# A change to a kernel

A Trainium2 kernel in Tile for eight cores. Each change is traced through the code before it is run; then its result is given, and at the end why.

## The inputs

From the reference program:

~~~python
kernel_name = 'mk_flamingo_gated_d1_seqx_r4_ba1ed9'
~~~

The reference program's inputs, by name, type and shape, before any split over the cores:

~~~text
x: bfloat16 [4, 512, 512]
fside_BxS2xS2_0: bfloat16 [4, 512, 512]
ctx_1024: bfloat16 [4, 512, 256]
g_xattn: bfloat16 [1]
g_ffn: bfloat16 [1]
L0_ffn_gate_w: bfloat16 [16, 512]
L0_ffn_gate_b: bfloat16 [16]
L0_ffn_w1_shared: bfloat16 [512, 352]
L0_ffn_w2_shared: bfloat16 [352, 512]
L0_ffn_w3_shared: bfloat16 [512, 352]
L0_ffn_w1_routed: bfloat16 [16, 512, 352]
L0_ffn_w2_routed: bfloat16 [16, 352, 512]
L0_ffn_w3_routed: bfloat16 [16, 512, 352]
~~~

## The kernel

This version passes the check below. Parts that the changes do not touch are left out, as marked.

~~~python
from concourse import mybir
import concourse.bass as bass
from concourse import dve_ops
from concourse.libnrt import PhysicalAddress, get_dma_mask_from_physical
from concourse.replica_groups import logical_to_physical_core_id
from concourse.masks import make_identity, make_upper_triangular
F32 = mybir.dt.float32
BF16 = mybir.dt.bfloat16
FP16 = mybir.dt.float16
I16 = mybir.dt.int16
I32 = mybir.dt.int32
ALU = mybir.AluOpType
ACTF = mybir.ActivationFunctionType
AX = mybir.AxisListType
EPSQ = 1e-6
QMAX = 127.0
RND = 1536.0
NRES = 10
# ... lines 19 to 34 stand in the diff
    out = outs[0]
# ... lines 36 to 42 stand in the diff
        tc.sbuf_pool(name="keep", bufs=1) as kp,
# ... lines 44 to 56 stand in the diff
        gwr = cp.tile([16, 512], BF16, name="gwr")
        SP.dma_start(gwr[:], ins["L0_ffn_gate_w"][:, :])
        gb = cp.tile([128, 16], BF16, name="gb")
        SP.dma_start(gb[:], ins["L0_ffn_gate_b"][None, :].to_broadcast([128, 16]))
        W1, W3, W2 = [], [], []
        pair = [None]
        def load_expert(pool, e):
            if e == 0:
                s1, s3, s2 = (ins[f"L0_ffn_w{i}_shared"][:, :] for i in (1, 3, 2))
            else:
                s1, s3, s2 = (ins[f"L0_ffn_w{i}_routed"][e - 1] for i in (1, 3, 2))
            if 1 <= e <= 4:
                if e % 2:
                    pair[0] = pool.tile([128, 2, 2, 4, H], BF16, name=f"wpair{e // 2}", tag=f"wpair{e // 2}")
                w1, w3 = pair[0][:, (e - 1) % 2, 0], pair[0][:, (e - 1) % 2, 1]
            else:
                w1 = pool.tile([128, 4, H], BF16, name=f"w1_{e}")
                w3 = pool.tile([128, 4, H], BF16, name=f"w3_{e}")
            w2 = pool.tile([128, 3, 512], BF16, name=f"w2_{e}")
            SP.dma_start(w1[:], s1.rearrange("(k p) h -> p k h", p=128))
            SP.dma_start(w3[:], s3.rearrange("(k p) h -> p k h", p=128))
            SP.dma_start(w2[:, 0:2, :], s2[0:256, :].rearrange("(k p) d -> p k d", p=128))
            G.memset(w2[0:32, 2, :], 0.0)
            SP.dma_start(w2[32:128, 2, :], s2[256:352, :])
            W1.append(w1)
            W3.append(w3)
            W2.append(w2)
        for e in range(NRES):
            load_expert(wp, e)
        idf = cp.tile([128, 128], F32, name="idf")
        make_identity(nc, idf[:])
        idb = cp.tile([128, 128], BF16, name="idb")
        idh = cp.tile([128, 128], FP16, name="idh")
        G.tensor_copy(idh[:], idf[:])
        G.tensor_copy(idb[:], idf[:])
        iop = cp.tile([128, 1024], FP16, name="iop")
        io1 = cp.tile([128, 256], BF16, name="io1")
        tri = cp.tile([128, 128], BF16, name="tri")
        oneb = cp.tile([128, 128], BF16, name="oneb")
        G.memset(oneb[:], 1.0)
        make_upper_triangular(nc, tri[:], val=1.0, diag=False)
        G.iota(iop[:], [[1, 1024]], base=1, channel_multiplier=0, allow_small_or_imprecise_dtypes=True)
        G.iota(io1[:], [[1, 256]], base=1, channel_multiplier=0, allow_small_or_imprecise_dtypes=True)
        hlf = cp.tile([128, 4], F32, name="hlf")
        G.memset(hlf[:, 0:2], 0.5)
        G.memset(hlf[:, 2:4], -0.5)
        ones = cp.tile([128, 128], FP16, name="ones")
        G.memset(ones[:], 1.0)
        epsc = cp.tile([128, 1], F32, name="epsc")
        V.memset(epsc[:], 1e-5)
        tg = cp.tile([128, 2], F32, name="tg")
        x1 = kp.tile([128, 2, 512], F32, name="x1")
        x2 = kp.tile([128, 2, 512], BF16, name="x2")
        x2T = kp.tile([128, 4, 256], BF16, name="x2T")
        r1k = kp.tile([128, 2, 16], F32, name="r1k")
        cnt = kp.tile([128, 3, 16], I32, name="cnt")
        sc = kp.tile([128, 2, 16], F32, name="sc")
        mk = kp.tile([128, 2, 16], BF16, name="mk")
# ... lines 115 to 319 stand in the diff
            V.memset(t8[:, :, 4:8], -3e38)
# ... lines 321 to 352 stand in the diff
            tc.sbuf_pool(name="m1", bufs=2, reuse_waits="tile") as mp,
            tc.psum_pool(name="ph", bufs=1, reuse_waits="tile") as pp,
            tc.manual_schedule(engines={PE_, ACT_, DVE_}),
        ):
            for e in range(NRES, NE + 1):
                load_expert(wp2, e)
            yT = mp.tile([128, 4, YW], BF16, name="yT", bufs=1)
            C = mp.tile([128, 8, 256], BF16, name="C", bufs=1)
            def bank2(tag, shape=(128, 4, 256), dt=F32):
                return pp.tile(list(shape), dt, name=tag, tag=tag, bufs=1)
            P, X, HC, HH, H1, H3 = {}, {}, {}, {}, {}, {}
            def onehot(e):
                P[e] = mp.tile([128, 2, 256], BF16, name="P", bufs=3)
                for j in range(2):
                    V.tensor_scalar(P[e][:, j, :], io1[:], r1k[:, j, e:e + 1], None, ALU.is_equal)
            def up_half(wt, moving, tag, wrap=lambda ap: ap):
                h = bank2(tag)
                for c, o in enumerate(CO):
                    for k in range(4):
                        T.matmul(wrap(h[:, c, :]), wt[:, k, o:o + 128], wrap(moving[:, k, :]), start=(k == 0), stop=(k == 3))
                return h
            sm = {n: mp.tile(s, d, name=n, bufs=1) for n, s, d in (
                ("off", [128, 16], F32), ("pk", [128, 2, 16], F32), ("pr", [128, 2, 16], F32), ("ki", [128, 2, 8], I32))}
            def packed():
                o, pk, pr, ki = (sm[n] for n in ("off", "pk", "pr", "ki"))
                V.tensor_scalar(o[:], cnt[:, 1, :], -256.0, None, ALU.add)
                V.tensor_scalar(ssum[:], ssum[:], 0.25, None, ALU.mult)
                V.tensor_tensor(pr[:], sc[:], mk[:], ALU.mult)
                V.tensor_tensor(pk[:], mk[:], o[:].unsqueeze(1).to_broadcast([128, 2, 16]), ALU.mult)
                V.tensor_tensor(pk[:], pk[:], r1k[:], ALU.add)
                for j in range(2):
                    V.scalar_tensor_tensor(pk[:, j, :], pr[:, j, :], ssum[:, j:j + 1], pk[:, j, :], ALU.mult, ALU.add)
                for j in range(2):
                    V.max(k8[:, j, :], pk[:, j, :])
                V.tensor_copy(ki[:], k8[:])
                V.tensor_copy(p8[:], ki[:])
                V.tensor_tensor(pk[:, :, 0:8], k8[:], p8[:], ALU.subtract)
                V.tensor_copy(k8[:], p8[:])
                V.tensor_scalar(p8[:], pk[:, :, 0:8], 4.0, None, ALU.mult)
            Wt = [mp.tile([128, 1024], BF16, name=f"Wt{j}", bufs=1) for j in range(2)]
            def weight(j, k):
                d = Wt[j] if k == 0 else mp.tile([128, 1024], BF16, name="Wk", bufs=3)
                V.tensor_scalar(d[:], iop[:], k8[:, j, k:k + 1], p8[:, j, k:k + 1], ALU.is_equal, ALU.mult)
                if k:
                    G.tensor_tensor(Wt[j][:], Wt[j][:], d[:], ALU.add)
            h1 = up_half(W1[0], x2T, "h1")
            h3 = up_half(W3[0], x2T, "h3")
            onehot(0)
            onehot(1)
            onehot(2)
            packed()
            sl = mp.tile([128, 3, 256], F32, name="hc")
            gs = mp.tile([128, 3, 256], BF16, name="g3", bufs=3)
            for c in range(3):
                S.activation(sl[:, c, :], h1[:, c, :], ACTF.Silu)
                V.tensor_tensor(gs[:, c, :], h3[:, c, :], sl[:, c, :], ALU.mult)
            why = "counts of a 0/1 mask over 256 tokens, raised to at least 1"
            def counts(en, r, lo, hi, o=0, m=NE):
                return nc.values_load_multi_w_load_instructions(
                    cnt[0:1, r, o:o + m], engines=[en], min_val=lo, max_val=hi, skip_runtime_bounds_check_because=why)[1]
            npe, nact, off = counts(PE_, 0, 1, 256), counts(ACT_, 0, 1, 256), counts(ACT_, 1, 256, 1280)
            ndve, n3 = counts(DVE_, 0, 1, 256), counts(DVE_, 2, 3, 768)
            def const_regs(eng, *vals):
                d = {}
                for v in vals:
                    d[v] = eng.alloc_register(f"c{v}")
                    eng.reg_mov(d[v], v)
                return d
            cpe, cact, cdve = const_regs(T, 1), const_regs(S, 1, 2, 3, 4, 256, YW), const_regs(V, 1, 3, 4, 256)
            rpe, ra3, rap, rv1, rv3, rv4, ryi, ryo = ({} for _ in range(8))
            def shapes(e):
                o = cpe[1]
                rpe[e] = T.shape_register(e)
                T.move_shape([rpe[e]], [[(o, npe[e]), (o, o), (o, o), (o, o)]])
                o, n = cact[1], nact[e]
                ra3[e], rap[e], ryi[e], ryo[e] = (S.shape_register(4 * (e % 7) + i) for i in range(4))
                S.move_shape([ra3[e], rap[e]],
                             [[(o, n), (cact[256], cact[3]), (o, o), (o, o)], [(o, n), (n, cact[3]), (o, o), (o, o)]])
                S.move_shape([ryi[e], ryo[e]],
                             [[(o, n), (0, cact[2]), (cact[256], cact[4]), (o, o)],
# ... lines 433 to 438 left out
            ra4 = {0: S.shape_register(28), 1: S.shape_register(29)}
            def gather(e, tag="g"):
                g = bank2(tag)
                r = rpe[e]
                for k in range(4):
                    for j in range(2):
                        T.matmul(g[:, k, :].shape_from_register(r), x2[:, j, k * 128:(k + 1) * 128],
                                 P[e][:, j, :].shape_from_register(r), start=(j == 0), stop=(j == 1))
                X[e] = mp.tile([128, 4, 256], BF16, name="xg", bufs=3)
                if e < 2:
                    o = cact[1]
                    S.move_shape([ra4[e]], [[(o, nact[e]), (cact[256], cact[4]), (o, o), (o, o)]])
                    S.activation(X[e][:].shape_from_register(ra4[e]), g[:].shape_from_register(ra4[e]), ACTF.Copy)
                else:
                    V.custom_op(dve_ops.TENSOR_SCALAR_MUL_SAT, out=X[e][:].shape_from_register(rv4[e]),
                                in0=g[:].shape_from_register(rv4[e]), s0=1.0, s1=1.0, imm2=3e38)
            def up(e):
                def wrap(ap):
                    return ap.shape_from_register(rpe[e])
                h1 = up_half(W1[e + 1], X[e], "h1", wrap)
                hc = mp.tile([128, 3, 256], F32, name="hc")
                S.activation(hc[:].shape_from_register(rap[e]), h1[:, 0:3, :].shape_from_register(ra3[e]), ACTF.Copy)
                if e >= 2:
                    down(e - 2)
                if e + 2 < NE:
                    gather(e + 2)
                h3 = up_half(W3[e + 1], X[e], "h3", wrap)
                hf = hc[:].rearrange("p c s -> p (c s)")
                V.custom_op(dve_ops.TENSOR_MUL_SAT, out=hf.shape_from_register(rv1[e]), in0=h3[:, 0:3, :].shape_from_register(rv3[e]),
                            in1=hf.shape_from_register(rv1[e]), s0=3e38, s1=-3e38)
                HH[e] = mp.tile([128, 3, 256], BF16, name="g3", bufs=3)
                S.activation(HH[e][:].shape_from_register(ra3[e]), hc[:].shape_from_register(rap[e]), ACTF.Silu)
            def down(e, tag="y"):
                y = bank2(tag)
                r = rpe[e]
                for k in range(4):
                    for c in range(3):
                        T.matmul(y[:, k, :].shape_from_register(r), W2[e + 1][:, c, k * 128:(k + 1) * 128],
                                 HH[e][:, c, :].shape_from_register(r), start=(c == 0), stop=(c == 2))
                S.activation(yT[:].rearrange("p k (b s) -> p k b s", s=256).shape_from_register(ryo[e]),
                             y[:].unsqueeze(2).to_broadcast([128, 4, YW // 256, 256]).shape_from_register(ryi[e]), ACTF.Copy)
            def turn(j):
                cps = bank2("gy"[j], (128, 8, 128), BF16)
                for t in range(8):
                    T.transpose(cps[:, t, :], Wt[j][:, t * 128:(t + 1) * 128], idb[:])
                V.tensor_copy(C[:, :, j * 128:(j + 1) * 128], cps[:])
            for e in range(3):
                shapes(e)
            gather(0)
            gather(1, "y")
            for e in range(NE):
                if e + 3 < NE:
                    shapes(e + 3)
                    onehot(e + 3)
                up(e)
                if e == 0:
                    acc = bank2("y", (128, 2, 512))
                    for j in range(2):
                        for c in range(3):
                            T.matmul(acc[:, j, :], gs[:, c, j * 128:(j + 1) * 128], W2[0][:, c, :], start=(c == 0), stop=(c == 2))
                    for j in range(2):
                        V.scalar_tensor_tensor(x1[:, j, :], acc[:, j, :], tg[:, 1:2], x1[:, j, :], ALU.mult, ALU.add)
                if 1 <= e < 9:
                    weight((e - 1) // 4, (e - 1) % 4)
            down(NE - 2)
            turn(0)
            down(NE - 1, "h1")
            turn(1)
            acc = [pp.tile([128, 2, 512], F32, name="acc", tag=t, bufs=1) for t in ("g", "y")]
            YN = {}
            def yturn(u):
                ps = bank2(("h3", "h1")[u % 2], (128, 2, 512), BF16)
                for i in range(2):
                    t = 2 * u + i
                    for k in range(4):
                        T.transpose(ps[:, i, k * 128:(k + 1) * 128], yT[:, k, 256 + t * 128:384 + t * 128], idb[:])
                YN[u] = mp.tile([128, 2, 512], BF16, name="yn", **(dict(tag="hc") if u < 2 else dict(tag="xg", bufs=3)))
                (S.copy if u == 1 else V.tensor_copy)(YN[u][:], ps[:])
            def combine(j, u):
                for i in range(2):
                    t = 2 * u + i
                    T.matmul(acc[j][:, 0, :], C[:, t, j * 128:(j + 1) * 128], YN[u][:, i, :], start=(t == 0), stop=(t == 7))
            def finish(j):
                f = kp.tile([128, 512], BF16, name=f"fin{j}")
                V.scalar_tensor_tensor(f[:], acc[j][:, 0, :], tg[:, 1:2], x1[:, j, :], ALU.mult, ALU.add)
                return f
            for u in range(4):
                yturn(u)
                if u > 1:
                    combine(0, u - 2)
            combine(0, 2)
            combine(0, 3)
            every = [wp.tile([128, 8, 512], BF16, name=f"every{j}", tag=f"wpair{j}") for j in range(2)]
            outr = out[:, :, :].flatten_outer_dims().rearrange("(r p j) d -> j p r d", r=8, j=2)
            with tc.collective(replica_groups=[list(range(8))], shared_outs=[t[:] for t in every], sems=2) as cc:
                for j in range(2):
                    if j:
                        for u in range(4):
# ... lines 537 to 548 stand in the diff
~~~

## The check

Each version is built for the chip and then run in the instruction-level simulator with its race detector on. The run must end, and the outputs must be finite and agree with the reference within bounds. A version can fail by a data race, a semaphore race, a deadlock, NaN or inf, wrong values, a read of memory that it has not written, or a refusal by the build. The simulator fills memory that was never written with NaN and refuses most reads of bytes that still belong to an earlier tile. Tile gives a tile its slot at its first write; tiles of one tag take their slots in the order in which the code first writes them, while other ready work may be reordered; a deadlock over slots is found when the kernel is built. The race detector takes semaphore waits and drains, with what follows from them, as order. Queue order serves between TensorE's matmuls and transposes, except in the row-tile case below; on another engine it does not order a compute instruction's write after an earlier compute instruction's read, whatever the distance. It also counts as data races, when nothing orders them, two engines on one PSUM bank and 32-partition quadrant, reads included; two matmuls from different row tiles of one tiling mode into one bank and quadrant; and two Pool instructions in which different Q7 cores both read or both write the same 16 partitions, the cores being counted from each operand's start partition. A wait on an engine's compute instruction covers its earlier compute instructions. Most reads of SBUF or PSUM bytes last written under another tensor's name are refused, padding included.

## Change 1, to the kernel above

~~~diff
--- before.py
+++ after.py
@@ -19,16 +19,14 @@
 def input_shard_spec():
     ab = ("core_a", "core_b")
     return {
-        "x": (ab, None, None),
-        "fside_BxS2xS2_0": (ab, None, None),
+        "x": (ab, "hbm", None),
+        "fside_BxS2xS2_0": (ab, "hbm", None),
         "ctx_1024": (ab, None, None),
     }
-def route(arm, rank):
+def route(arm, src, dst):
     first = arm.logical - arm.logical % 8
-    src = logical_to_physical_core_id(first + rank, arm.node_id_4)
-    dst = logical_to_physical_core_id(first, arm.node_id_4)
-    to = PhysicalAddress.from_phys(dst, node_id=arm.node_id_4)
-    return rank, to, get_dma_mask_from_physical(src, dst)
+    src, dst = (logical_to_physical_core_id(first + r, arm.node_id_4) for r in (src, dst))
+    return PhysicalAddress.from_phys(dst, node_id=arm.node_id_4), get_dma_mask_from_physical(src, dst)
 def kernel(tc, ins, outs):
     nc = tc.nc
     V, S, G, T, SP = nc.vector, nc.scalar, nc.gpsimd, nc.tensor, nc.sync
@@ -36,7 +34,7 @@
     x, guw, dw = ins["x"], ins["fside_BxS2xS2_0"], ins["ctx_1024"]
     NE, H = 16, 352
     CO = (0, 128, 224)
-    half = nc.vector.partition_id() % 2
+    PE_, ACT_, DVE_ = mybir.EngineType.PE, mybir.EngineType.Activation, mybir.EngineType.DVE
     with (
         tc.sbuf_pool(name="const", bufs=1) as cp,
         tc.sbuf_pool(name="wts", bufs=1) as wp,
@@ -44,13 +42,12 @@
     ):
         sp_pool = tc.sbuf_pool(name="s1", bufs=1)
         sp = sp_pool.__enter__()
-        xb = sp.tile([128, 4, 512], BF16, name="xb")
-        wg = sp.tile([128, 4, 512], BF16, name="wg")
+        xb = sp.tile([128, 2, 512], BF16, name="xb")
+        wg = sp.tile([128, 2, 512], BF16, name="wg")
         wd = sp.tile([128, 4, 256], BF16, name="wd")
-        for h, q in enumerate((SP, S)):
-            q.dma_start(xb[:, 2 * h:2 * h + 2, :], x[0, h * 256:(h + 1) * 256, :].rearrange("(p j) d -> p j d", j=2))
-        SP.dma_start(wg[:], guw[0].rearrange("(j p) d -> p j d", p=128))
-        S.dma_start(wd[:], dw[0].rearrange("(j p) d -> p j d", p=128))
+        SP.dma_start(xb[:], x[0].rearrange("(p j) d -> p j d", j=2))
+        S.dma_start(wg[:], guw[0].rearrange("(j p) d -> p j d", p=128))
+        SP.dma_start(wd[:], dw[0].rearrange("(j p) d -> p j d", p=128))
         gcol = cp.tile([128, 2], BF16, name="gcol")
         SP.dma_start(gcol[:, 0:1], ins["g_xattn"][None, :].to_broadcast([128, 1]))
         SP.dma_start(gcol[:, 1:2], ins["g_ffn"][None, :].to_broadcast([128, 1]))
@@ -115,205 +112,257 @@
         ssum = kp.tile([128, 2], F32, name="ssum")
         k8 = kp.tile([128, 2, 8], F32, name="k8")
         p8 = kp.tile([128, 2, 8], F32, name="p8")
-        with tc.psum_pool(name="p1", bufs=1) as pp:
-            def small(n, name, dt=F32):
-                return sp.tile([128, n], dt, name=name)
-            st = sp.tile([128, 4, 6], F32, name="st")
-            mv = sp.tile([128, 4, 2], F32, name="mv")
-            sd, rs = small(4, "sd"), small(4, "rs")
-            xn = sp.tile([128, 4, 512], FP16, name="xn")
-            xa = sp.tile([128, 4, 512], FP16, name="xa")
-            wa = sp.tile([128, 4, 512], BF16, name="wa")
-            wda = sp.tile([128, 4, 256], BF16, name="wda")
-            xm2 = sp.tile([128, 2, 512], FP16, name="xm2")
-            xm1 = sp.tile([128, 512], FP16, name="xm1")
-            dum = small(1, "dum")
-            S.activation(dum[:], epsc[:], ACTF.Sqrt)
-            for h in range(2):
-                hs = slice(2 * h, 2 * h + 2)
-                for j in (2 * h, 2 * h + 1):
-                    V.bn_stats(st[:, j, :], xb[:, j, :])
-                for j in (2 * h, 2 * h + 1):
-                    V.bn_aggr(mv[:, j, :], st[:, j, :])
-                S.activation(sd[:, hs], mv[:, hs, 1], ACTF.Sqrt, bias=epsc[:])
-                V.reciprocal(rs[:, hs], sd[:, hs])
-                for j in (2 * h, 2 * h + 1):
-                    V.tensor_scalar(xn[:, j, :], xb[:, j, :], mv[:, j, 0:1], rs[:, j:j + 1], ALU.subtract, ALU.mult)
-                V.tensor_scalar(xa[:, hs, :].bitcast(I16), xn[:, hs, :].bitcast(I16), 0x7FFF, None, ALU.bitwise_and)
-                V.tensor_tensor(xm2[:, h, :], xa[:, 2 * h, :], xa[:, 2 * h + 1, :], ALU.max)
-            V.tensor_tensor(xm1[:], xm2[:, 0, :], xm2[:, 1, :], ALU.max)
-            for j in range(4):
-                S.activation(wa[:, j, :], wg[:, j, :], ACTF.Abs)
-            S.activation(wda[:], wd[:], ACTF.Abs)
-            wm2 = sp.tile([128, 2, 512], BF16, name="wm2")
-            wm1 = sp.tile([128, 512], BF16, name="wm1")
-            V.tensor_tensor(wm2[:], wa[:, 0:2, :], wa[:, 2:4, :], ALU.max)
-            V.tensor_tensor(wm1[:], wm2[:, 0, :], wm2[:, 1, :], ALU.max)
-            def col_amax_T(m, c, ident, tag):
-                ps = pp.tile([128, c, 128], m.dtype, name="ca", tag="ca", bufs=2)
+        def small(n, name, dt=F32):
+            return sp.tile([128, n], dt, name=name)
+        ex1 = sp.tile([128, 2, 8], F32, name="ex1")
+        wall = sp.tile([128, 2, 1028], BF16, name="wall")
+        ex2 = sp.tile([128, 2, 2], F32, name="ex2")
+        with (
+            tc.psum_pool(name="p1", bufs=1) as pp,
+            tc.manual_schedule(engines={PE_, ACT_, DVE_}),
+            tc.collective(replica_groups=[list(range(8))], shared_outs=[ex1[:], wall[:], ex2[:]], sems=3) as cc,
+        ):
+            def exchange(i, slots, mine):
+                for arm in tc.SwitchCoreId([mybir.EngineType.Pool]):
+                    r = arm.logical % 8
+                    for to in (r ^ 1, r):
+                        pa, mask = route(arm, r, to)
+                        cc.remote_dma(slots[:, r % 2, :], mine, remote_sem=cc.sems[i], pid=pa.pnc, routing_id=pa.rid,
+                                      dma_engine_mask=mask)
+                cc.wait_inc(cc.sems[i], 32, acquire=[slots])
+            def tr(shape, dt):
+                return pp.tile(shape, dt, name="tr", tag="tr", bufs=2)
+            def turn(src, c, ident):
+                ps = tr([128, c, 128], src.dtype)
                 for k in range(c):
-                    T.transpose(ps[:, k, :], m[:, k * 128:(k + 1) * 128], ident)
-                am = small(c, f"{tag}_am")
-                V.tensor_reduce(am[:], ps[:], axis=AX.X, op=ALU.max)
-                return am
-            def inv_floor(am, c, tag):
-                V.tensor_scalar(am[:], am[:], EPSQ, None, ALU.max)
-                iv = small(c, f"{tag}_iv")
-                V.reciprocal(iv[:], am[:])
-                return iv
-            awg = col_amax_T(wm1, 4, idb[:], "wg")
-            awgi = inv_floor(awg, 4, "wg")
-            axx = col_amax_T(xm1, 4, idh[:], "xx")
-            def bcast(col, c, tag):
-                ps = pp.tile([128, c * 128], F32, name=f"bc_{tag}", tag="bc", bufs=2)
+                    T.transpose(ps[:, k, :], src[:, k * 128:(k + 1) * 128], ident)
+                return ps
+            def bcast(col, c):
+                ps = pp.tile([128, c * 128], F32, name="bc", tag="bc", bufs=3)
                 for k in range(c):
                     T.transpose(ps[:, k * 128:(k + 1) * 128], col[:, k:k + 1].to_broadcast([128, 128]), idf[:])
                 return ps
+            def mag(dst, src):
+                V.tensor_scalar(dst.bitcast(I16), src.bitcast(I16), 0x7FFF, None, ALU.bitwise_and)
+            st, mv = sp.tile([128, 2, 6], F32, name="st"), sp.tile([128, 2, 2], F32, name="mv")
+            sd, rs, dum = small(2, "sd"), small(2, "rs"), small(1, "dum")
+            xn = sp.tile([128, 2, 512], FP16, name="xn")
+            xa = sp.tile([128, 2, 512], FP16, name="xa")
+            xm = sp.tile([128, 512], FP16, name="xm")
+            wa = sp.tile([128, 2, 512], BF16, name="wa")
+            wm = sp.tile([128, 512], BF16, name="wm")
+            am1 = small(8, "am1")
+            S.activation(dum[:], epsc[:], ACTF.Sqrt)
+            for j in range(2):
+                V.bn_stats(st[:, j, :], xb[:, j, :])
+            for j in range(2):
+                V.bn_aggr(mv[:, j, :], st[:, j, :])
+            S.activation(sd[:], mv[:, :, 1], ACTF.Sqrt, bias=epsc[:])
+            mag(wa[:], wg[:])
+            V.tensor_tensor(wm[:], wa[:, 0, :], wa[:, 1, :], ALU.max)
+            psw = turn(wm, 4, idb[:])
+            V.reciprocal(rs[:], sd[:])
+            for j in range(2):
+                V.tensor_scalar(xn[:, j, :], xb[:, j, :], mv[:, j, 0:1], rs[:, j:j + 1], ALU.subtract, ALU.mult)
+            mag(xa[:], xn[:])
+            V.tensor_tensor(xm[:], xa[:, 0, :], xa[:, 1, :], ALU.max)
+            psx = turn(xm, 4, idh[:])
+            V.tensor_reduce(am1[:, 4:8], psw[:], axis=AX.X, op=ALU.max)
+            V.tensor_reduce(am1[:, 0:4], psx[:], axis=AX.X, op=ALU.max)
+            exchange(0, ex1[:], am1[:])
+            wda = sp.tile([128, 4, 256], BF16, name="wda")
+            dm2, dm1 = sp.tile([128, 2, 256], BF16, name="dm2"), sp.tile([128, 256], BF16, name="dm1")
+            mag(wda[:], wd[:])
+            V.tensor_tensor(dm2[:], wda[:, 0:2, :], wda[:, 2:4, :], ALU.max)
+            V.tensor_tensor(dm1[:], dm2[:, 0, :], dm2[:, 1, :], ALU.max)
+            psd = turn(dm1, 2, idb[:])
+            awd, awdi = small(2, "awd"), small(2, "awdi")
+            V.tensor_reduce(awd[:], psd[:], axis=AX.X, op=ALU.max)
+            V.tensor_scalar(awd[:], awd[:], EPSQ, None, ALU.max)
+            V.reciprocal(awdi[:], awd[:])
+            gwT = sp.tile([128, 4, 16], FP16, name="gwT")
+            pg = tr([128, 4, 16], BF16)
+            for k in range(4):
+                T.transpose(pg[:, k, :], gwr[:, k * 128:(k + 1) * 128], idb[0:16, 0:16])
+            S.copy(gwT[:], pg[:])
+            psg = tr([128, 16], F32)
+            for k in range(4):
+                T.matmul(psg[:], ones[:], gwT[:, k, :], start=(k == 0), stop=(k == 3))
+            gsum, gb5 = small(16, "gsum"), sp.tile([128, 2, 16], F32, name="gb5")
+            S.copy(gsum[:], psg[:])
+            V.tensor_scalar(gb5[:], gb[:].unsqueeze(1).to_broadcast([128, 2, 16]), 0.5, None, ALU.add)
+            amx, awi = small(8, "amx"), small(4, "awi")
             r1, s0, s1_, y1_ = (small(4, f"q1_{i}") for i in range(4))
-            V.scalar_tensor_tensor(r1[:], axx[:], EPSQ, awgi[:], ALU.max, ALU.mult)
+            V.tensor_tensor(amx[:], ex1[:, 0, :], ex1[:, 1, :], ALU.max)
+            V.tensor_scalar(amx[:], amx[:], EPSQ, None, ALU.max)
+            V.reciprocal(awi[:], amx[:, 4:8])
+            V.tensor_tensor(r1[:], amx[:, 0:4], awi[:], ALU.mult)
             S.activation(s0[:], r1[:], ACTF.Sqrt)
             V.tensor_scalar(s1_[:], s0[:], EPSQ, None, ALU.max)
-            sbp = bcast(s1_, 4, "s1")
+            sbp = bcast(s1_, 4)
             V.reciprocal(y1_[:], s1_[:])
-            ybp = bcast(y1_, 4, "y1")
-            sb = sp.tile([128, 512], F32, name="sb")
+            ybp = bcast(y1_, 4)
+            yb2 = bcast(y1_, 4)
+            S.activation(dum[:], s0[:, 0:1], ACTF.Silu)
+            S.activation(tg[:], gcol[:], ACTF.Tanh)
             yb = sp.tile([128, 512], F32, name="yb")
-            S.copy(sb[:], sbp[:])
-            S.copy(yb[:], ybp[:])
-            zc = small(1, "zc")
-            V.tensor_scalar(zc[:], s0[:, 0:1], 0.0, None, ALU.min)
-            S.activation(tg[:], gcol[:], ACTF.Tanh, bias=zc[:])
-            def quant(js, n, src, srca, bsb, bps, mx, iv, dst, by_pool, tag):
-                c = n // 128
-                m = len(js)
-                lo, hi = js[0], js[-1] + 1
-                for j in js:
-                    scr = sp.tile([128, n], BF16, name="scr", tag="scr", bufs=2)
-                    V.tensor_tensor_reduce(scr[:], srca[:, j, :], bps, 1.0, 0.0, ALU.mult, ALU.max, accum_out=mx[:, j:j + 1])
-                V.tensor_scalar(mx[:, lo:hi], mx[:, lo:hi], EPSQ, 1.0 / QMAX, ALU.max, ALU.mult)
-                V.reciprocal(iv[:, lo:hi], mx[:, lo:hi])
-                qi = sp.tile([128, m, n], I16, name="qi", tag="qi", bufs=2)
-                q = sp.tile([128, m, n], BF16, name="q", tag="q", bufs=2)
-                for i, j in enumerate(js):
-                    if j in by_pool:
-                        t = sp.tile([128, n], F32, name="t", tag="t", bufs=4)
-                        G.tensor_tensor(t[:], src[:, j, :], bsb, ALU.mult)
-                        S.mul(qi[:, i, :], t[:], iv[:, j:j + 1])
-                    else:
-                        V.scalar_tensor_tensor(qi[:, i, :], src[:, j, :], iv[:, j:j + 1], bps, ALU.mult, ALU.mult)
-                V.tensor_scalar(q[:], qi[:], QMAX, -QMAX, ALU.min, ALU.max)
-                ps = pp.tile([128, c, m * 128], BF16, name="qT", tag="qT", bufs=2)
-                for i in range(m):
-                    for k in range(c):
-                        T.transpose(ps[:, k, i * 128:(i + 1) * 128], q[:, i, k * 128:(k + 1) * 128], idb[:])
-                S.copy(dst, ps[:])
-            wqT = sp.tile([128, 4, 512], BF16, name="wqT")
-            xqT = sp.tile([128, 4, 512], BF16, name="xqT")
-            wsc, wiv, xsc, xiv = (small(4, f"sc_{i}") for i in range(4))
-            for js in ((0, 1), (2, 3)):
-                quant(js, 512, wg, wa, sb[:], sbp[:], wsc, wiv, wqT[:, :, js[0] * 128:(js[1] + 1) * 128], (1, 2, 3), "w")
-            for js in ((0, 1), (2, 3)):
-                quant(js, 512, xn, xa, yb[:], ybp[:], xsc, xiv, xqT[:, :, js[0] * 128:(js[1] + 1) * 128], (1, 3), "x")
-            wscp = bcast(wsc, 4, "wsc")
+            S.copy(yb[:], yb2[:])
+            def row_max(src, bps, mx):
+                scr = sp.tile([128, src.shape[-1]], BF16, name="scr", tag="scr", bufs=2)
+                V.tensor_tensor_reduce(scr[:], src, bps, 1.0, 0.0, ALU.mult, ALU.max, accum_out=mx)
+            def scales(mx, iv):
+                V.tensor_scalar(mx, mx, EPSQ, 1.0 / QMAX, ALU.max, ALU.mult)
+                V.reciprocal(iv, mx)
+            def clamp(q, qi):
+                V.tensor_scalar(q, qi, QMAX, -QMAX, ALU.min, ALU.max)
+            wmsg = sp.tile([128, 1028], BF16, name="wmsg")
+            wsc = wmsg[:, 1024:1028].bitcast(F32)
+            wqT = wmsg[:, 0:1024].rearrange("p (k r) -> p k r", k=4)
+            wiv = small(2, "wiv")
+            wqi, wq = sp.tile([128, 2, 512], I16, name="wqi"), sp.tile([128, 2, 512], BF16, name="wq")
+            for j in range(2):
+                row_max(wa[:, j, :], sbp[:], wsc[:, j:j + 1])
+            scales(wsc, wiv[:])
+            for j in range(2):
+                V.scalar_tensor_tensor(wqi[:, j, :], wg[:, j, :], wiv[:, j:j + 1], sbp[:], ALU.mult, ALU.mult)
+                clamp(wq[:, j, :], wqi[:, j, :])
+                ps = turn(wq[:, j, :], 4, idb[:])
+                S.copy(wqT[:, :, j * 128:(j + 1) * 128], ps[:])
+            exchange(1, wall[:], wmsg[:])
+            xsc, xiv = small(2, "xsc"), small(2, "xiv")
+            xqi, xq = sp.tile([128, 2, 512], I16, name="xqi"), sp.tile([128, 2, 512], BF16, name="xq")
+            xqT = sp.tile([128, 4, 256], BF16, name="xqT")
+            t = sp.tile([128, 512], F32, name="t")
+            G.tensor_tensor(t[:], xn[:, 1, :], yb[:], ALU.mult)
+            for j in range(2):
+                row_max(xa[:, j, :], ybp[:], xsc[:, j:j + 1])
+            scales(xsc[:], xiv[:])
+            S.mul(xqi[:, 1, :], t[:], xiv[:, 1:2])
+            V.scalar_tensor_tensor(xqi[:, 0, :], xn[:, 0, :], xiv[:, 0:1], ybp[:], ALU.mult, ALU.mult)
+            for j in range(2):
+                clamp(xq[:, j, :], xqi[:, j, :])
+                ps = turn(xq[:, j, :], 4, idb[:])
+                (V.tensor_copy if j else S.copy)(xqT[:, :, j * 128:(j + 1) * 128], ps[:])
+            wscp = pp.tile([128, 512], F32, name="bc", tag="bc", bufs=3)
+            wsc2 = [wall[:, h, 1024:1028].bitcast(F32) for h in range(2)]
+            for k in range(4):
+                T.transpose(wscp[:, k * 128:(k + 1) * 128], wsc2[k // 2][:, k % 2:k % 2 + 1].to_broadcast([128, 128]), idf[:])
             wscb = sp.tile([128, 512], F32, name="wscb")
             S.copy(wscb[:], wscp[:])
-            dm2 = sp.tile([128, 2, 256], BF16, name="dm2")
-            dm1 = sp.tile([128, 256], BF16, name="dm1")
-            V.tensor_tensor(dm2[:], wda[:, 0:2, :], wda[:, 2:4, :], ALU.max)
-            V.tensor_tensor(dm1[:], dm2[:, 0, :], dm2[:, 1, :], ALU.max)
-            awd = col_amax_T(dm1, 2, idb[:], "wd")
-            awdi = inv_floor(awd, 2, "wd")
-            gwT = sp.tile([128, 4, 16], FP16, name="gwT")
-            pg = pp.tile([128, 4, 16], BF16, name="pg", tag="ca", bufs=2)
-            for k in range(4):
-                T.transpose(pg[:, k, :], gwr[:, k * 128:(k + 1) * 128], idb[0:16, 0:16])
-            V.tensor_copy(gwT[:], pg[:])
-            psg = pp.tile([128, 16], F32, name="psg", tag="ca", bufs=2)
-            for k in range(4):
-                T.matmul(psg[:], ones[:], gwT[:, k, :], start=(k == 0), stop=(k == 3))
-            gsum = small(16, "gsum")
-            V.tensor_copy(gsum[:], psg[:])
-            gb5 = sp.tile([128, 2, 16], F32, name="gb5")
-            V.tensor_scalar(gb5[:], gb[:].unsqueeze(1).to_broadcast([128, 2, 16]), 0.5, None, ALU.add)
-            a = sp.tile([128, 4, 256], F32, name="a")
+            a = sp.tile([128, 2, 256], F32, name="a")
+            aa = sp.tile([128, 2, 256], F32, name="aa")
             am = sp.tile([128, 256], F32, name="am")
-            aa = sp.tile([128, 4, 256], F32, name="aa")
-            for j in range(4):
+            hh, sg = sp.tile([128, 2, 512], F32, name="hh"), sp.tile([128, 2, 256], F32, name="sg")
+            for j in range(2):
                 ph = pp.tile([128, 512], F32, name="ph", tag="ph", bufs=2)
-                for k in range(4):
-                    T.matmul(ph[:], xqT[:, k, j * 128:(j + 1) * 128], wqT[:, k, :], start=(k == 0), stop=(k == 3))
-                hh = sp.tile([128, 512], F32, name="hh", bufs=2)
-                V.tensor_tensor(hh[:], ph[:], wscb[:], ALU.mult)
-                sg = sp.tile([128, 256], F32, name="sg", bufs=2)
-                S.activation(sg[:], hh[:, 0:256], ACTF.Silu, scale=xsc[:, j:j + 1])
-                V.scalar_tensor_tensor(a[:, j, :], hh[:, 256:512], xsc[:, j:j + 1], sg[:], ALU.mult, ALU.mult)
+                for h in range(2):
+                    for k in range(4):
+                        T.matmul(ph[:, h * 256:(h + 1) * 256], xqT[:, k, j * 128:(j + 1) * 128],
+                                 wall[:, h, k * 256:(k + 1) * 256], start=(k == 0), stop=(k == 3))
+                for h in range(2):
+                    V.tensor_tensor(hh[:, j, h * 256:(h + 1) * 256], ph[:, h * 256:(h + 1) * 256],
+                                    wscb[:, h * 256:(h + 1) * 256], ALU.mult)
+                S.activation(sg[:, j, :], hh[:, j, 0:256], ACTF.Silu, scale=xsc[:, j:j + 1])
+                V.scalar_tensor_tensor(a[:, j, :], hh[:, j, 256:512], xsc[:, j:j + 1], sg[:, j, :], ALU.mult, ALU.mult)
                 S.activation(aa[:, j, :], a[:, j, :], ACTF.Abs)
-                if j == 1:
-                    V.tensor_tensor(am[:], aa[:, 0, :], aa[:, 1, :], ALU.max)
-                elif j > 1:
-                    V.tensor_tensor(am[:], aa[:, j, :], am[:], ALU.max)
-            axa = col_amax_T(am, 2, idf[:], "xa")
+            V.tensor_tensor(am[:], aa[:, 0, :], aa[:, 1, :], ALU.max)
+            psa = turn(am, 2, idf[:])
+            am2 = small(2, "am2")
+            V.tensor_reduce(am2[:], psa[:], axis=AX.X, op=ALU.max)
+            exchange(2, ex2[:], am2[:])
+            axa = small(2, "axa")
             r2, s2_, y2_ = (small(2, f"q2_{i}") for i in range(3))
+            V.tensor_tensor(axa[:], ex2[:, 0, :], ex2[:, 1, :], ALU.max)
             V.scalar_tensor_tensor(r2[:], axa[:], EPSQ, awdi[:], ALU.max, ALU.mult)
             G.tensor_tensor(s2_[:], r2[:], hlf[:, 0:2], ALU.pow)
             V.tensor_scalar(s2_[:], s2_[:], EPSQ, None, ALU.max)
-            s2p = bcast(s2_, 2, "s2")
+            s2p = bcast(s2_, 2)
+            s2p2 = bcast(s2_, 2)
             V.reciprocal(y2_[:], s2_[:])
-            y2p = bcast(y2_, 2, "y2")
+            y2p = bcast(y2_, 2)
             sb2 = sp.tile([128, 256], F32, name="sb2")
-            S.copy(sb2[:], s2p[:])
+            S.copy(sb2[:], s2p2[:])
             dqT = sp.tile([128, 2, 512], BF16, name="dqT")
             aqT = sp.tile([128, 2, 256], BF16, name="aqT")
-            dsc, div = small(4, "dsc"), small(4, "div")
-            asc, aiv = small(2, "asc"), small(2, "aiv")
-            ao = sp.tile([128, 2, 256], F32, name="ao")
-            aoa = sp.tile([128, 2, 256], F32, name="aoa")
-            V.tensor_copy(ao[:], a[:, bass.ds(half * 2, 2), :])
-            V.tensor_copy(aoa[:], aa[:, bass.ds(half * 2, 2), :])
-            quant((0, 1), 256, wd, wda, sb2[:], s2p[:], dsc, div, dqT[:, :, 0:256], (1,), "d")
-            quant((2, 3), 256, wd, wda, sb2[:], s2p[:], dsc, div, dqT[:, :, 256:512], (2, 3), "d")
-            quant((0, 1), 256, ao, aoa, None, y2p[:], asc, aiv, aqT[:], (), "a")
-            dscp = bcast(dsc, 4, "dsc")
+            dsc, div, asc, aiv = small(4, "dsc"), small(4, "div"), small(2, "asc"), small(2, "aiv")
+            dqi, dq = sp.tile([128, 4, 256], I16, name="dqi"), sp.tile([128, 4, 256], BF16, name="dq")
+            aqi, aq = sp.tile([128, 2, 256], I16, name="aqi"), sp.tile([128, 2, 256], BF16, name="aq")
+            t2 = sp.tile([128, 2, 256], F32, name="t2")
+            def turn2(q, dst, copy):
+                ps = tr([128, 2, 256], BF16)
+                for i in range(2):
+                    for k in range(2):
+                        T.transpose(ps[:, k, i * 128:(i + 1) * 128], q[:, i, k * 128:(k + 1) * 128], idb[:])
+                copy(dst, ps[:])
+            for j in range(4):
+                row_max(wda[:, j, :], s2p[:], dsc[:, j:j + 1])
+            scales(dsc[:], div[:])
+            for j in (2, 3):
+                G.tensor_tensor(t2[:, j - 2, :], wd[:, j, :], sb2[:], ALU.mult)
+                S.mul(dqi[:, j, :], t2[:, j - 2, :], div[:, j:j + 1])
+            for j in (0, 1):
+                V.scalar_tensor_tensor(dqi[:, j, :], wd[:, j, :], div[:, j:j + 1], s2p[:], ALU.mult, ALU.mult)
+            clamp(dq[:, 0:2, :], dqi[:, 0:2, :])
+            turn2(dq[:, 0:2, :], dqT[:, :, 0:256], S.copy)
+            dscp = bcast(dsc, 4)
             dscb = sp.tile([128, 512], F32, name="dscb")
             S.copy(dscb[:], dscp[:])
+            for j in range(2):
+                row_max(aa[:, j, :], y2p[:], asc[:, j:j + 1])
+            scales(asc[:], aiv[:])
+            for j in range(2):
+                V.scalar_tensor_tensor(aqi[:, j, :], a[:, j, :], aiv[:, j:j + 1], y2p[:], ALU.mult, ALU.mult)
+            clamp(dq[:, 2:4, :], dqi[:, 2:4, :])
+            turn2(dq[:, 2:4, :], dqT[:, :, 256:512], S.copy)
+            clamp(aq[:], aqi[:])
+            turn2(aq[:], aqT[:], V.tensor_copy)
             V.tensor_scalar(asc[:], asc[:], tg[:, 0:1], None, ALU.mult)
             st2 = sp.tile([128, 2, 6], F32, name="st2")
             mv2 = sp.tile([128, 2, 2], F32, name="mv2")
             rs2, ve2, hrs, nm2 = small(2, "rs2"), small(2, "ve2"), small(2, "hrs"), small(2, "nm2")
             lg = sp.tile([128, 2, 16], F32, name="lg")
-            pls = []
-            for j in range(2):
-                py = pp.tile([128, 512], F32, name="py", tag="ph", bufs=2)
+            yy = sp.tile([128, 2, 512], F32, name="yy")
+            hi = sp.tile([128, 2, 4, 128], FP16, name="hi")
+            lo = sp.tile([128, 2, 4, 128], FP16, name="lo")
+            tps = []
+            for j in range(2):
+                py = pp.tile([128, 512], F32, name="ph", tag="ph", bufs=2)
                 for k in range(2):
                     T.matmul(py[:], aqT[:, k, j * 128:(j + 1) * 128], dqT[:, k, :], start=(k == 0), stop=(k == 1))
-                yy = sp.tile([128, 512], F32, name="yy", bufs=2)
-                V.scalar_tensor_tensor(yy[:], py[:], asc[:, j:j + 1], dscb[:], ALU.mult, ALU.mult)
-                V.tensor_tensor(x1[:, j, :], yy[:], xb[:, bass.ds(half * 2 + j, 1), :].rearrange("p a d -> p (a d)"), ALU.add)
-                tp = pp.tile([128, 4, 128], F32, name="x1T", tag="qT", bufs=2)
+                V.scalar_tensor_tensor(yy[:, j, :], py[:], asc[:, j:j + 1], dscb[:], ALU.mult, ALU.mult)
+                V.tensor_tensor(x1[:, j, :], yy[:, j, :], xb[:, j, :], ALU.add)
+            for j in range(2):
+                tp = tr([128, 4, 128], F32)
                 for k in range(4):
                     T.transpose(tp[:, k, :], x1[:, j, k * 128:(k + 1) * 128], idf[:])
-                hi = sp.tile([128, 4, 128], FP16, name="hi", bufs=2)
-                lo = sp.tile([128, 4, 128], FP16, name="lo", bufs=2)
-                S.copy(hi[:], tp[:])
+                S.copy(hi[:, j], tp[:])
+                tps.append(tp)
+            for j in range(2):
                 V.bn_stats(st2[:, j, :], x1[:, j, :])
-                V.tensor_tensor(lo[:], tp[:], hi[:], ALU.subtract)
+            for j in range(2):
                 V.bn_aggr(mv2[:, j, :], st2[:, j, :])
-                pl = pp.tile([128, 16], F32, name="pl", tag="ca", bufs=2)
-                for k in range(4):
-                    T.matmul(pl[:], hi[:, k, :], gwT[:, k, :], start=(k == 0), stop=False)
-                for k in range(4):
-                    T.matmul(pl[:], lo[:, k, :], gwT[:, k, :], start=False, stop=(k == 3))
-                pls.append(pl)
             V.tensor_scalar(ve2[:], mv2[:, :, 1], 1e-5, None, ALU.add)
             G.tensor_tensor(rs2[:], ve2[:], hlf[:, 2:4], ALU.pow)
             V.tensor_scalar(nm2[:], mv2[:, :, 0], -1.0, None, ALU.mult)
+            pl = pp.tile([128, 2, 16], F32, name="sm", tag="sm", bufs=1)
+            for j in range(2):
+                V.tensor_tensor(lo[:, j], tps[j][:], hi[:, j], ALU.subtract)
+                for k in range(4):
+                    T.matmul(pl[:, j, :], hi[:, j, k, :], gwT[:, k, :], start=(k == 0), stop=False)
+                for k in range(4):
+                    T.matmul(pl[:, j, :], lo[:, j, k, :], gwT[:, k, :], start=False, stop=(k == 3))
             V.tensor_scalar(hrs[:], rs2[:], 0.5, None, ALU.mult)
             for j in range(2):
-                V.scalar_tensor_tensor(lg[:, j, :], gsum[:], nm2[:, j:j + 1], pls[j][:], ALU.mult, ALU.add)
+                V.scalar_tensor_tensor(lg[:, j, :], gsum[:], nm2[:, j:j + 1], pl[:, j, :], ALU.mult, ALU.add)
                 S.activation(sc[:, j, :], lg[:, j, :], ACTF.Tanh, scale=hrs[:, j:j + 1])
+            for j in range(2):
+                V.tensor_scalar(x2[:, j, :], x1[:, j, :], mv2[:, j, 0:1], rs2[:, j:j + 1], ALU.subtract, ALU.mult)
+                ps = turn(x2[:, j, :], 4, idb[:])
+                S.copy(x2T[:, :, j * 128:(j + 1) * 128], ps[:])
             sc2 = sp.tile([128, 2, 16], F32, name="sc2")
             t8 = sp.tile([128, 2, 8], F32, name="t8")
-            probs = sp.tile([128, 2, 16], BF16, name="probs")
+            one16, cum = small(16, "one16"), small(16, "cum")
+            G.memset(one16[:], 1.0)
             V.scalar_tensor_tensor(sc[:], sc[:], 0.5, gb5[:], ALU.mult, ALU.add)
             for j in range(2):
                 V.max(t8[:, j, :], sc[:, j, :])
@@ -321,32 +370,21 @@
             for j in range(2):
                 V.match_replace(sc2[:, j, :], t8[:, j, :], sc[:, j, :], -3e38)
             V.tensor_tensor(mk[:], sc2[:], sc[:], ALU.not_equal)
-            V.tensor_reduce(ssum[:], t8[:, :, 0:4], axis=AX.X, op=ALU.add)
-            V.reciprocal(ssum[:], ssum[:])
-            rk = pp.tile([128, 2, 16], F32, name="rk", tag="ca", bufs=2)
-            cn = pp.tile([128, 16], F32, name="cn", tag="bc", bufs=2)
+            rk = pp.tile([128, 2, 16], F32, name="sm", tag="sm", bufs=1)
+            cn = pp.tile([128, 16], F32, name="bc", tag="bc", bufs=3)
             T.matmul(cn[:], oneb[:], mk[:, 0, :], start=True, stop=False)
             T.matmul(cn[:], oneb[:], mk[:, 1, :], start=False, stop=True)
             T.matmul(rk[:, 0, :], tri[:], mk[:, 0, :], start=True, stop=True)
             T.matmul(rk[:, 1, :], oneb[:], mk[:, 0, :], start=True, stop=False)
             T.matmul(rk[:, 1, :], tri[:], mk[:, 1, :], start=False, stop=True)
+            V.tensor_reduce(ssum[:], t8[:, :, 0:4], axis=AX.X, op=ALU.add)
+            V.reciprocal(ssum[:], ssum[:])
             V.tensor_scalar(cnt[:, 0, :], cn[:], 1.0, None, ALU.max)
             V.scalar_tensor_tensor(r1k[:], rk[:], 1.0, mk[:], ALU.add, ALU.mult)
             V.tensor_scalar(cnt[:, 2, :], cn[:], 1.0, 3.0, ALU.max, ALU.mult)
-            cum = small(16, "cum")
-            one16 = small(16, "one16")
-            G.memset(one16[:], 1.0)
             V.tensor_tensor_scan(cum[:], one16[:], cn[:], 0.0, ALU.mult, ALU.add)
             V.scalar_tensor_tensor(cnt[:, 1, :], cum[:], 256.0, cn[:], ALU.add, ALU.subtract)
-            for j in range(2):
-                V.tensor_scalar(x2[:, j, :], x1[:, j, :], mv2[:, j, 0:1], rs2[:, j:j + 1], ALU.subtract, ALU.mult)
-            for j in range(2):
-                ps = pp.tile([128, 4, 128], BF16, name="x2p", tag="qT", bufs=2)
-                for k in range(4):
-                    T.transpose(ps[:, k, :], x2[:, j, k * 128:(k + 1) * 128], idb[:])
-                S.copy(x2T[:, :, j * 128:(j + 1) * 128], ps[:])
         sp_pool.__exit__(None, None, None)
-        PE_, ACT_, DVE_ = mybir.EngineType.PE, mybir.EngineType.Activation, mybir.EngineType.DVE
         YW = 1536
         with (
             tc.sbuf_pool(name="wts2", bufs=1, reuse_waits="tile") as wp2,
@@ -537,12 +575,13 @@
                             combine(1, u)
                     f = finish(j)
                     for arm in tc.SwitchCoreId([mybir.EngineType.Pool]):
-                        rank, to, mask = route(arm, arm.logical % 8)
+                        rank = arm.logical % 8
+                        to, mask = route(arm, rank, 0)
                         cc.remote_dma(every[j][:, rank, :], f[:], remote_sem=cc.sems[j], pid=to.pnc, routing_id=to.rid,
                                       dma_engine_mask=mask)
                 for arm in tc.SwitchCoreId([mybir.EngineType.Pool, mybir.EngineType.SP]):
                     if arm.logical % 8 == 0:
-                        total = sum(route(arm, r)[2].bit_count() for r in range(8))
+                        total = sum(route(arm, r, 0)[1].bit_count() for r in range(8))
                         for j in range(2):
                             cc.wait_inc(cc.sems[j], total, acquire=[every[j][:]])
                             SP.dma_start(outr[j], every[j][:])
~~~

### Trace

1. Hunks in order.
 - `input_shard_spec`: `x` and `fside_BxS2xS2_0` gain an "hbm" split. `route` now takes a source and a destination rank and returns two values.
 - `half` goes, and `PE_, ACT_, DVE_` are defined earlier.
 - `xb` and `wg` shrink to [128, 2, 512], with new DMA queues.
 - The `p1` block is rewritten under `manual_schedule` and a `collective` with `ex1`, `wall`, `ex2` and 3 semaphores. PSUM tags are `tr`(2), `bc`(3), `ph`(2), `sm`(1).
 - The routing tail is reordered; `one16` moves earlier.
 - The final send uses the new `route` signature.

2. Names. The old `route` returned the rank first; both later users were rewritten: `to, mask = route(arm, rank, 0)` and `route(arm, r, 0)[1].bit_count()`. In `src, dst = (... for r in (src, dst))` the tuple is evaluated before rebinding. `turn` is redefined later with another signature, as are `pp` and `cc`, but the first `turn`, `tr` and `exchange` have no calls after that. `half` has no printed use left.

3. Sharding. Each core formerly took rows from `half * 2` of `(p j)` blocks of 256, with half = id % 2. Now `x[0]` has 256 rows, `xb` takes `(p j)` with j=2, and the slot is `r % 2`. If the hbm index is that low bit, rank 0 has gate rows 0..255 and rank 1 has rows 256..511. The matmul into `ph[:, h*256:...]` uses `wall[:, h, k*256:(k+1)*256]`, so h=0 gives the Silu columns 0:256 and h=1 the others. `wscp` block k takes slot k//2, column k%2: block 3 is row 256+128+p, matching `(j p)`. Shapes and order agree.

4. PSUM space: 2+3+2+1 = 8 banks. The widest `tr` tile is [128, 4, 128] F32 = 2048 bytes, one bank; `bc` with c=4 is 512 F32, one bank. It fits exactly.

5. Can the slots deadlock under fixed engine order? `tr`: psw, psx, psd, pg, psg, and so on. psd takes psw's slot; `tensor_reduce(am1[:, 4:8], psw)` stands before `turn(dm1...)`. psg takes psd's, read by the `awd` reduce above it. Middle trip: the aq `turn2` takes the slot of the dq 0:2 one, copied by `S.copy` earlier. Last: `turn(x2[:, 0])` takes tps[0]'s slot, whose last reader is the `lo[:, 0]` subtract, earlier.
 `bc`: sbp, ybp, yb2, wscp, s2p, s2p2, y2p, dscp, cn. wscp follows the `wqi` reads of sbp; s2p follows the `xqi` read of ybp; y2p follows `S.copy(wscb)`; dscp follows the `dqi` reads of s2p; cn follows `S.copy(sb2)`. `sm`: rk follows the `lg` reads of pl. Every release precedes its reuse in program order, and program order is itself a legal schedule, so no cycle forms.

6. Accumulation groups. `pl[:, 0]` finishes its eight matmuls before `pl[:, 1]` uses start, which clears the bank's bits but not data, as the Trainium skill's PSUM page states. `ph` halves run h=0 to completion, then h=1. `psg`, `cn` and `rk` are sequential also. No group is open when another starts.

7. Do ACT and DVE meet in one bank? ACT has its own copies: `yb2` for `yb`, `s2p2` for `sb2`. `tps[j]` is read by `S.copy(hi)` and by DVE for `lo`, but the latter consumes `hi`, so it waits. No undirected pair remains.

8. Exchange counts. `for to in (r ^ 1, r)`: each core receives one message from its neighbour and one from itself, into slots r%2 = 0 and 1. Every byte of `ex1`, `wall` and `ex2` is thus written. The wait is 32. The final gather shows one message is worth `mask.bit_count()`, so 32 requires 16 bits for self and for the neighbour. The two share an SEngine and the skill gives 16 SDMA engines per core; the mask function's result is not printed. With fewer bits the wait would hang; nothing printed shows that. Each exchange has its own semaphore, so no increment of another exchange can fill the count.

9. Order of exchanges. Sends precede waits in each; exchange 1 needs `wmsg`, which needs exchange 0 on the same core, symmetric with the neighbour. No circular wait. `acquire=[slots]` makes the reads of `ex1`, `wall` and `ex2` depend on the wait, the same form as `acquire=[every[j][:]]`.

10. Are sources overwritten while a peer send reads them? `am1`, `wmsg` and `am2` lie in `s1`, whose bytes `wts2` and `m1` reuse, while the old source `fin` lay in `keep`. For `am1` and `wmsg`, the peer's next message implies it had received the earlier one. For `am2` no later message closes the point. Tile's release depends on all accessors, a DMA's read included, and `reuse_waits="tile"` waits on releases. Whether a remote send's read is released by a local completion is not printed. This stays the riskiest lifetime.

11. Bitcast message. `wsc = wmsg[:, 1024:1028].bitcast(F32)` is two fp32 at byte 2048, aligned; slot 1 is at 2056+2048, also aligned. The name stays `wmsg`/`wall`, so the name rule holds. Moving the fp32 halves as BF16 could show a NaN pattern in a low half, about 256 of 65536 patterns. The send is a same-dtype copy and every compute read casts back to F32. Only a finiteness check on DMA payload would object; none is printed.

12. Operands. GpSimd reads `xn`, `yb`, `wd`, `sb2`, `r2`, `ve2`: all SBUF. Row maxima take one PSUM input (`sbp`, `ybp`, `s2p`, `y2p`). `lo` takes PSUM `tp` and SBUF `hi`. `cn` is the only PSUM input of its instructions. All legal. Transposes write the input dtype.

13. Values. `amx` is the max over both slots, clamped by EPSQ, then multiplied by the reciprocal: the old r1. `axa` is the max over both halves of tokens, as before. `tg` loses only a zero bias. `gsum`, `gb5`, `lg`, `ssum` and `cnt` keep their formulas; `one16` is set before the scan. Values follow the old arithmetic.

14. Weighing. No certain fault was found. The riskiest new access is the neighbour's write into `wall`, closed by `cc.wait_inc(cc.sems[i], 32, acquire=[slots])`. What remains open is the 16-bit mask, the send source `am2`, and the bf16 view of fp32 scales. The forecast is a pass, with a race over the reused source or a hang on the count as the likelier alternatives.

Verdict before the run: it passes the check (chance of passing: 68 in 100).

### Result

The version produced NaN or inf.

~~~text
concourse.bass_interp.WorkerFailure: Worker process crashed during simulation: 1 (exit code 1), 5 (exit code 1)
Worker 1 raised bass_rust.NonfiniteError: wmsg_1366 has 1 nan elements, 0.0007599708171206226%
(The other workers' errors are in this exception's `raised`, and on stderr.)
~~~

## Trying a fix

Step 11 named this fault. Worker 1 reports 1 NaN in `wmsg`: 1 of 128 × 1028 = 131584 BF16 elements is 0.00076 percent. `exchange(1, wall[:], wmsg[:])` reads the `wsc` halves as BF16. An integer payload type leaves every bit as it is.

~~~diff
--- before.py
+++ after.py
@@ -116,5 +116,5 @@
             return sp.tile([128, n], dt, name=name)
         ex1 = sp.tile([128, 2, 8], F32, name="ex1")
-        wall = sp.tile([128, 2, 1028], BF16, name="wall")
+        wall = sp.tile([128, 2, 1028], I16, name="wall")
         ex2 = sp.tile([128, 2, 2], F32, name="ex2")
         with (
@@ -216,7 +216,7 @@
             def clamp(q, qi):
                 V.tensor_scalar(q, qi, QMAX, -QMAX, ALU.min, ALU.max)
-            wmsg = sp.tile([128, 1028], BF16, name="wmsg")
+            wmsg = sp.tile([128, 1028], I16, name="wmsg")
             wsc = wmsg[:, 1024:1028].bitcast(F32)
-            wqT = wmsg[:, 0:1024].rearrange("p (k r) -> p k r", k=4)
+            wqT = wmsg[:, 0:1024].bitcast(BF16).rearrange("p (k r) -> p k r", k=4)
             wiv = small(2, "wiv")
             wqi, wq = sp.tile([128, 2, 512], I16, name="wqi"), sp.tile([128, 2, 512], BF16, name="wq")
@@ -259,5 +259,5 @@
                     for k in range(4):
                         T.matmul(ph[:, h * 256:(h + 1) * 256], xqT[:, k, j * 128:(j + 1) * 128],
-                                 wall[:, h, k * 256:(k + 1) * 256], start=(k == 0), stop=(k == 3))
+                                 wall[:, h, k * 256:(k + 1) * 256].bitcast(BF16), start=(k == 0), stop=(k == 3))
                 for h in range(2):
                     V.tensor_tensor(hh[:, j, h * 256:(h + 1) * 256], ph[:, h * 256:(h + 1) * 256],
~~~

The send then reads and writes I16, which has no NaN, while `wqT` and the matmul take BF16 views and the scales keep their F32 views, so values, sizes and counts stay. The new risk is a refusal of an I16 payload or view, which is small. Faults that the crash may have hidden weigh more: the count of 32, the lifetime of `am2`, or a race between the exchanges. Chance of passing: 77 in 100.

The patched version failed with a semaphore race.

~~~text
concourse.bass_interp.WorkerRaceCondition: Worker process crashed during simulation: 1 (exit code 1), 2 (exit code 1), 3 (exit code 1), 4 (exit code 1), 5 (exit code 1), 6 (exit code 1), 7 (exit code 1), 8 (exit code 1)
Worker 1 raised bass_rust.SemaphoreRace: core 3 (I-5123) increments semaphore 255:monotonic_255 from 18 to 20 and is ordered neither after Pool's earlier waits for it nor after every update those waits counted: on hardware it may be what one of them saw instead.
(The other workers' errors are in this exception's `raised`, and on stderr.)
~~~

### A second try, on top of the first

The run shows the first fault gone: no NaN is reported, and a fault that it hid shows. Worker 1 reports core 3 raising semaphore 255 from 18 to 20. Eight ready signals of 2 likely make the first collective's 16, so this is likely a ready signal of the final collective. The change put a first collective over all eight cores in front, but its sends go only to `(r ^ 1, r)`. A core outside the pair can therefore reach the second collective with nothing that follows this core's first Pool wait. One repair is word from every core, sent after its wait and read before the `wpair` slots come free. `ex1` is the earliest and smallest exchange: `am1` goes to all eight, slot `r ^ to`, so slots 0 and 1 hold the pair.

~~~diff
--- before.py
+++ after.py
@@ -115,5 +115,5 @@
         def small(n, name, dt=F32):
             return sp.tile([128, n], dt, name=name)
-        ex1 = sp.tile([128, 2, 8], F32, name="ex1")
+        ex1 = sp.tile([128, 8, 8], F32, name="ex1")
         wall = sp.tile([128, 2, 1028], I16, name="wall")
         ex2 = sp.tile([128, 2, 2], F32, name="ex2")
@@ -126,9 +126,12 @@
                 for arm in tc.SwitchCoreId([mybir.EngineType.Pool]):
                     r = arm.logical % 8
-                    for to in (r ^ 1, r):
+                    peers = (r ^ 1, r) if i else tuple(range(8))
+                    for to in peers:
                         pa, mask = route(arm, r, to)
-                        cc.remote_dma(slots[:, r % 2, :], mine, remote_sem=cc.sems[i], pid=pa.pnc, routing_id=pa.rid,
+                        slot = r % 2 if i else r ^ to
+                        cc.remote_dma(slots[:, slot, :], mine, remote_sem=cc.sems[i], pid=pa.pnc, routing_id=pa.rid,
                                       dma_engine_mask=mask)
-                cc.wait_inc(cc.sems[i], 32, acquire=[slots])
+                    total = sum(route(arm, p, r)[1].bit_count() for p in peers)
+                    cc.wait_inc(cc.sems[i], total, acquire=[slots])
             def tr(shape, dt):
                 return pp.tile(shape, dt, name="tr", tag="tr", bufs=2)
~~~

Every core's read of `ex1` now follows a send from each core, which follows that core's first wait, and `wall`, `ex2` and the expert matmuls follow that read before the second ready signal. `amx` still takes the pair's two slots. The risks are masks of other widths, which `total` counts for each receiver, the announcement inside the arms, and a further race, for instance over `am2`. `ex1` grows by only 192 bytes per partition. Chance of passing: 66 in 100.

The patched version passed the check.

The race detector and the output check accept the patched version, which was not run on a chip. The all-core exchange cures the race. It gives up the pair-only first exchange: `amx` now waits for all eight cores, earlier than the race requires. `ex1` is not the "smallest exchange": `am1` holds 8 F32 per partition, `am2` 2. Sending `am2` to all eight cores is another place to mend; no run tried it.

## Why change 1 failed

The check lists "NaN or inf" among the failures, and the simulator tests most operands that an instruction or a DMA reads in the dtype of the view through which they are read, which for the send of `wmsg[:]` is BF16. The 256 low halves in one core's `wmsg`, at 254 NaN patterns in 65536, give about one NaN per core if the bits are spread evenly. Before the change no message carried fp32 bits in a BF16 tile. The first patch leaves bytes and values as they were, so it satisfies the check instead of curing a numerical fault.

On a chip the same bytes are copied and read back as fp32, so only the checker objects.

The second fault is one of order. An increment from another core that a wait did not count is safe only when it comes after the wait, or after all the increments that the wait counted. Before the change there was one collective in the printed code, so likely no second round of ready signals met a first one. Pair messages order a core after its neighbour's wait and after nobody else's.

The trace in hindsight. Step 11 reached the first fault and closed it wrongly. It counted "about 256 of 65536 patterns" (254 NaN and two infinities), then dismissed them with "Only a finiteness check on DMA payload would object; none is printed". The check's list of failures names NaN and inf apart from its demand on the outputs.

The step also never multiplied its rate by the 256 scales in `wmsg`. About one hit per core over eight cores makes a hit nearly certain under evenly spread bits.

Steps 8 and 9 looked for races and circular waits among the three exchanges and the neighbour alone. Neither asked how the final collective, over the same eight cores, is ordered after the first one's opening wait. The forecast named a race, but over the reused source. The patched version passes with `am2` and the masks as they were, so neither the source nor the masks needed a repair. The last patch also put the masks' own bit counts in place of the constant 32, so its pass does not show that 32 was the right count.

Step 5's `bc` tour omits the release of `yb2`, which `S.copy(yb[:], yb2[:])` has read. Its conclusion stands.

To carry over. When fp32 values are packed into a BF16 tile for a message, count how many low halves can form non-finite bf16 patterns, because this simulator judged the send's operand as BF16, the dtype of the view through which the send read it. When a second collective follows one whose messages do not reach every core, ask what orders each core's second ready signal after every other core's first wait, or after the increments that this wait counted.
